# A change to a kernel

A Trainium2 kernel in raw Bass. Each change is traced through the code before it is run; then its result is given, and at the end why.

## The inputs

From the reference program:

~~~python
kernel_name = 'mk_adj_resnorm_d4_adj_r2_85d72c'
~~~

The reference program's inputs, by name, type and shape:

~~~text
x: float32 [8, 1024, 128]
adj: float32 [1024, 1024]
L0_gnn_g_w: float32 [257]
L0_gnn_g_b: float32 []
L0_gnn_weight: float32 [128, 128]
L0_gnn_bias: float32 [128]
L1_gnn_w: float32 [128, 128]
L1_gnn_a_src: float32 [128]
L1_gnn_a_dst: float32 [128]
L2_gnn_Theta1: float32 [640, 128]
L2_gnn_bias: float32 [128]
L3_gnn_weight_1: float32 [128, 128, 7]
~~~

## The kernel

This version passes the check below. Parts that the changes do not touch are left out, as marked.

~~~python
from contextlib import ExitStack
import concourse.bass as bass
from concourse import mybir
ALU = mybir.AluOpType
ACT = mybir.ActivationFunctionType
F32 = mybir.dt.float32
F32R = mybir.dt.float32r
BF16 = mybir.dt.bfloat16
U8 = mybir.dt.uint8
P = 128
S = 2
Q4 = 4
# ... lines 13 to 30 left out
):
    B, N, D = x.shape
    NB = N // P
# ... lines 34 to 51 left out
    with ctx:
# ... lines 53 to 68 left out
        r5, r5r = twice("r5", 2 * N)
        h_ext = sb("h_ext", [P, S, NB, D + 1])
        ident = sb("ident", [P, P])
        eps_t = sb("eps_t", [P, NB])
        half_t = sb("half_t", [P, NB])
        minus_t = sb("minus_t", [P, NB])
        w0 = sb("w0", [P, D + 2])
        w1 = sb("w1", [P, D + 2])
        a_sd = sb("a_sd", [P, 2])
        w_r = sb("w_r", [P, 1])
        gb = sb("gb", [P, 1])
        g_i = sb("g_i", [P, 1])
        bias0 = sb("bias0", [P, D])
        bias2 = sb("bias2", [P, D])
        w2 = sb("w2", [P, 3, D])
        w3 = sb("w3", [P, 4, D])
        s_j = sb("s_j", [P, NB, S, 1])
        x_sum = sb("x_sum", [P, S, 2])
        u_sb = sb("u_sb", [P, S])
        mix = sb("mix", [P, S, D])
        att_w_t = mix[:, 0, :]
        row = sb("row", [P, S, D])
        y_t = row
        dst_t = sb("dst_t", [P, S, P])
        shift_t = sb("shift_t", [P, S, P])
        unwanted = sb("unwanted", [P, N], BF16)
        e_sd = sb("e_sd", [P, B, NB, 2])
        e_d2 = sb("e_d2", [P, B, NB])
        e_d8 = sb("e_d8", [P, B, NB])
        top = sb("top", [P, NB])
        z_t = sb("z_t", [P, NB])
        m_t = sb("m_t", [P, NB])
        shift = sb("shift", [P, B, 2, NB])
        r_den = sb("r_den", [P, NB])
        stats = sb("stats", [P, 2, Q4, 6])
        stats1 = sb("stats1", [P, NB, 6])
        mv0 = sb("mv0", [P, NB, S, 2])
        mv1 = sb("mv1", [P, S, NB, 2])
        mv2 = sb("mv2", [P, NB, S, 2])
        mv3 = sb("mv3", [P, 2, Q4, 2])
        var_e = sb("var_e", [P, NB])
        neg_m = sb("neg_m", [P, NB])
        rs0 = sb("rs0", [P, NB, S])
        nm0 = sb("nm0", [P, NB, S])
        rs1 = sb("rs1", [P, S, NB])
# ... lines 114 to 117 left out
        RING = 5
        ring = ctx.enter_context(nc.psum_tensor("ring", [P, RING, 512], F32))
        att = ctx.enter_context(nc.psum_tensor("att", [P, 3, 512], F32))
        GROUPS = [(0, 3), (3, 3), (6, 2)]
        TILES = 4
        def pair_of(p):
            return xq[p // 2][:, :, 2 * (p % 2):2 * (p % 2) + 2, :]
# ... lines 125 to 163 left out
        assert sum(SQ_MAXIMA) == 4 * NB
        place, kinds = {}, []
        def unit(kind, *name):
            place[name] = len(kinds)
            kinds.append(kind)
        def unit_x(p, s):
            for half in range(2):
                unit("a", "x", p, s, half)
        def unit_v(p):
            for s in range(S):
                for g in range(3):
                    unit("d", "v", p, s, g)
        def unit_at(ib):
            for half in range(2):
                unit("d", "at", ib, half)
        def unit_turn(p, s):
            for half in range(2):
                unit("a", "turn", p, s, half)
        def unit_head(p, s):
            for g in range(3):
                unit("a", "head", p, s, g)
        for s in range(S):
# ... lines 186 to 194 stand in the diff
        unit("d", "row", 0, 0)
        unit("d", "row", 0, 1)
        for ib in range(2, NB):
            if ib + 1 < NB:
                unit_at(ib + 1)
            unit("d", "row", 0, ib)
            if ib >= NB - 3 and ib < NB - 1:
# ... lines 202 to 210 stand in the diff
                if ib == 2:
                    if p == PAIRS - 1:
                        unit("a", "shift", 1)
                    unit_turn(p - 1, 0)
                if ib == 3:
                    unit_head(p - 1, 0)
                if ib == 4:
                    unit("a", "dst", S * p - S)
                    unit_turn(p - 1, 1)
                    if p + 1 < PAIRS:
                        unit_x(p + 1, 0)
                if ib == 5:
                    unit_head(p - 1, 1)
                    if p + 1 < PAIRS:
                        unit_x(p + 1, 1)
                    if p > 1:
                        unit("a", "shift", S * p - 2 * S)
                if ib == 6:
                    unit("a", "dst", S * p - S + 1)
        for u in range(2 * NB):
            unit("d", "sq", u)
            if u == 0:
                unit("a", "shift", 3)
# ... lines 234 to 237 left out
            if u == 2:
                unit("a", "dst", B - 2)
                unit_head(PAIRS - 1, 1)
            if u == 3:
                unit("a", "dst", B - 1)
            if u in SQ_SHIFT:
                unit("a", "shift", SQ_SHIFT[u])
        for p in range(PAIRS):
            for t in range(NB // 2):
                unit("a", "t", p, t)
            for ib in range(NB):
                unit("d", "y", p, ib)
            if p == 0:
                unit("a", "shift", B - 1)
            for hop in range(2):
                for ib in range(NB):
                    unit("d", "h", p, hop, ib)
        for p in range(PAIRS):
            for half in range(2):
                for s in range(S):
                    unit("a", "ut", p, half, s)
                    if half == 0 and s == 0:
                        for t in range(NB // 2):
                            unit("a", "t3", p, t)
            for ib in range(NB):
                unit("d", "z", p, ib)
        for q in range(QUADS):
            for ib in range(NB):
                unit("d", "f", q, ib)
        order = [kinds[:u + 1].count(kinds[u]) for u in range(len(kinds))]
# ... lines 268 to 276 left out
        made = sem("made")
# ... lines 278 to 285 left out
        unit_ready = sem("unit_ready")
        freed = {"a": sem("freed_by_scalar"), "d": sem("freed_by_vector")}
# ... lines 288 to 293 left out
        dst_out = [sem(f"dst_out{b}") for b in range(B)]
# ... lines 295 to 329 left out
        def v_view(bank, n):
            return ring[:, bank, 0:n * (D + 2)].rearrange("p (k c) -> p k c", c=D + 2)
        @block.sync
        def _(sp):
            def load_x(p):
                for s in range(S):
                    sp.dma_start(pair_of(p)[:, :, s, :], x_v[S * p + s]).then_inc(x_in[p], 16)
            def keep_h(b):
                sp.wait_ge(freed["a"], order[place["head", b // S, b % S, 2]])
                sp.dma_start(h_kept[b], h_stage).then_inc(h_saved[b], 16)
            def dst_to_row(b):
                sp.wait_ge(freed["a"], order[place["dst", b]])
                sp.dma_start(dst_row[b].rearrange("(ib p) -> ib p", p=P), dst_t[0:NB, b % S, :]).then_inc(dst_out[b], 16)
            def spread_dst(b):
                sp.wait_ge(dst_out[b], 16)
# ... lines 345 to 349 left out
            def shift_to_row(b):
                sp.wait_ge(freed["a"], order[place["shift", b]])
                sp.dma_start(shift_row[b].rearrange("(k ib p) -> (k ib) p", p=P, k=2),
                             shift_t[0:2 * NB, b % S, :]).then_inc(shift_out[b], 16)
# ... lines 354 to 369 left out
            sp.wait_ge(unit_ready, place["row", 0, NB - 1] + 1)
# ... lines 371 to 379 left out
            sp.wait_ge(unit_ready, place["row", 1, NB - 1] + 1)
# ... lines 381 to 410 left out
            for ib in range(NB):
                sp.wait_ge(unit_ready, place["h", PAIRS - 1, 1, ib] + 1)
# ... lines 413 to 416 left out
            for ib in range(NB):
                sp.wait_ge(unit_ready, place["ut", PAIRS - 1, ib // 4, S - 1] + 1)
# ... lines 419 to 429 left out
        def _(pe):
            begun = [0]
            def bank(*name):
                u = place[name]
                if u >= RING:
                    pe.wait_ge(freed[kinds[u - RING]], order[u - RING])
                return u % RING
            def ready(ins, *name):
                assert begun[0] == place[name], (name, begun[0])
                begun[0] += 1
                ins.then_inc(unit_ready, 1)
            def transposes_x(p, s):
                if s == 0:
                    pe.wait_ge(x_in[p], 32)
                for half in range(2):
                    b = bank("x", p, s, half)
                    for k in range(4):
                        last = nc.tensor.transpose(ring[:, b, k * P:(k + 1) * P],
                                                   pair_of(p)[:, half * 4 + k, s, :], ident[:])
                    ready(last, "x", p, s, half)
            def transposes_adj(ib):
                pe.wait_ge(adj_in[ib], 16)
                for half in range(2):
                    b = bank("at", ib, half)
                    for k in range(4):
                        jb = half * 4 + k
                        last = nc.tensor.transpose(ring[:, b, k * P:(k + 1) * P],
                                                   staged(ib)[:, jb * P:(jb + 1) * P], ident[:])
                    ready(last, "at", ib, half)
            def values(p):
                for s in range(S):
                    pe.wait_ge(freed["a"], order[place["x", p, s, 1]])
                    for g, (b0, n) in enumerate(GROUPS):
                        b = bank("v", p, s, g)
                        for k in range(n):
# ... lines 465 to 489 stand in the diff
                if p == 0:
# ... lines 491 to 496 stand in the diff
                                         start=(jb == 0 and n == 0), stop=False)
# ... lines 498 to 504 stand in the diff
                ready(last, "row", p, ib)
            def turn(p, s):
                for half in range(2):
                    pe.wait_ge(norm0_done, 2 * p + half + 1)
                    b = bank("turn", p, s, half)
                    for k in range(4):
                        last = nc.tensor.transpose(ring[:, b, k * P:(k + 1) * P],
                                                   pair_of(p)[:, half * 4 + k, s, :], ident[:])
                    ready(last, "turn", p, s, half)
            def heads(p, s):
                pe.wait_ge(freed["a"], order[place["turn", p, s, 1]])
                for g, (b0, n) in enumerate(GROUPS):
                    b = bank("head", p, s, g)
                    for k in range(n):
                        last = nc.tensor.matmul(v_view(b, n)[:, k, :], x_th[:, (b0 + k) * P:(b0 + k + 1) * P],
                                                w1[:], start=True, stop=True)
                    ready(last, "head", p, s, g)
            def turn_dst(b):
                pe.wait_ge(freed["a"], order[place["head", b // S, b % S, 2]])
                u = bank("dst", b)
                ready(nc.tensor.transpose(ring[0:NB, u, 0:P], e_sd[:, b, :, 1], ident[:]), "dst", b)
            def turn_shift(b):
                pe.wait_ge(shift_ready, b + 1)
                u = bank("shift", b)
                ready(nc.tensor.transpose(ring[0:2 * NB, u, 0:P], shift[:, b, :, :].rearrange("p k n -> p (k n)"), ident[:]),
# ... lines 530 to 543 left out
            def square(u):
# ... lines 545 to 547 left out
                b = bank("sq", u)
# ... lines 549 to 554 left out
                ready(last, "sq", u)
# ... lines 556 to 560 left out
            def cheb_transposes(p):
                pe.wait_ge(norm1_done, S * p + S)
                for t in range(NB // 2):
                    b = bank("t", p, t)
                    for k in range(2):
                        for s in range(S):
                            last = nc.tensor.transpose(ring[:, b, (k * S + s) * P:(k * S + s + 1) * P],
                                                       pair_of(p)[:, 2 * t + k, s, :], ident[:])
                    ready(last, "t", p, t)
            def cheb_first(p, ib):
                if p == 0 and ib == 0:
                    pe.wait_ge(w2_ready, 1)
                pe.wait_ge(freed["a"], order[place["t", p, ib // 2]])
                b = bank("y", p, ib)
                ready(times_w(b, ib, w2[:, 0, :], True), "y", p, ib)
            def cheb_row(p, hop, ib):
                if p == 0 and hop == 0:
                    pe.wait_ge(a_lo_done, ib + 1)
                b = bank("h", p, hop, ib)
                for jb in range(NB):
                    if ib == 0:
                        before = place["y", p, jb] if hop == 0 else place["h", p, 0, jb]
                        pe.wait_ge(freed["d"], order[before])
# ... lines 584 to 586 left out
                ready(times_w(b, ib, w2[:, hop + 1, :], False), "h", p, hop, ib)
            def conv_transposes(p):
                pe.wait_ge(norm2_done, 2 * p + 2)
                for t in range(NB // 2):
                    b = bank("t3", p, t)
                    for k in range(2):
                        for s in range(S):
                            last = nc.tensor.transpose(ring[:, b, (k * S + s) * P:(k * S + s + 1) * P],
                                                       pair_of(p)[:, 2 * t + k, s, :], ident[:])
                    ready(last, "t3", p, t)
            def conv_hop(p, half, s):
# ... lines 598 to 602 left out
                b = bank("ut", p, half, s)
# ... lines 604 to 608 left out
                ready(last, "ut", p, half, s)
            def conv_products(p, ib):
                if ib == 0:
                    pe.wait_ge(freed["a"], order[place["ut", p, 1, S - 1]])
                b = bank("z", p, ib)
# ... lines 614 to 619 left out
                ready(last, "z", p, ib)
            def conv_last(q, ib):
                if q == 0:
                    pe.wait_ge(at_in[ib], 64)
                b = bank("f", q, ib)
                for jb in range(NB):
                    if ib == 0:
                        pe.wait_ge(freed["d"], order[place["z", 2 * q + 1, jb]])
                    for n, (a, lo) in enumerate(((at_hi, 0), (at_hi, 1), (at_lo, 0))):
                        last = nc.tensor.matmul(ring[:, b, :], a[:, jb, ib * P:(ib + 1) * P],
                                                zq(q, lo)[:, jb, :, :].rearrange("p s d -> p (s d)"),
                                                start=(jb == 0 and n == 0), stop=(jb == NB - 1 and n == 2))
                ready(last, "f", q, ib)
            pe.wait_ge(made, 1)
            for s in range(S):
                transposes_x(0, s)
            pe.wait_ge(w_in, 16 * 7)
# ... lines 637 to 649 stand in the diff
            relation_mix(0, 1)
            for ib in range(2, NB):
                if ib + 1 < NB:
                    transposes_adj(ib + 1)
                relation_hop(0, ib)
                relation_mix(0, ib)
                if ib >= NB - 3 and ib < NB - 1:
# ... lines 657 to 667 stand in the diff
                    relation_mix(p, ib)
                    if ib == 2:
                        if p == PAIRS - 1:
                            turn_shift(1)
                        turn(p - 1, 0)
                    if ib == 3:
                        if p == 1:
                            pe.wait_ge(wsd_done, 1)
                        heads(p - 1, 0)
                    if ib == 4:
                        turn_dst(S * p - S)
                        turn(p - 1, 1)
                        if p + 1 < PAIRS:
                            transposes_x(p + 1, 0)
                    if ib == 5:
                        heads(p - 1, 1)
                        if p + 1 < PAIRS:
# ... lines 685 to 740 left out
        def _(act):
            def copy_x(p, s):
                if p == 1 and s == 0:
                    act.wait_ge(mask_made, NB // 2 + 2)
                for half in range(2):
                    u = place["x", p, s, half]
                    act.wait_ge(unit_ready, u + 1)
                    nc.scalar.activation(x_t0(p)[:, s, half * HALF:(half + 1) * HALF], ring[:, u % RING, :], ACT.Copy,
                                         accum_out=x_sum[:, s, half:half + 1]).then_inc(freed["a"], 1)
            def value_high(p):
                for s in range(S):
                    for g, (b0, n) in enumerate(GROUPS):
                        u = place["v", p, s, g]
                        act.wait_ge(unit_ready, u + 1)
                        nc.scalar.activation(v_hi[:, b0:b0 + n, s, :], v_view(u % RING, n)[:, :, 0:D], ACT.Copy,
                                             scale=w_r[:, 0:1]).then_inc(v_hi_done, 1)
            def copy_small(to, n, *name):
                u = place[name]
                act.wait_ge(unit_ready, u + 1)
# ... lines 760 to 768 stand in the diff
                    act.wait_ge(unit_ready, u + 1)
                    nc.scalar.activation(at_hi[:, 4 * half:4 * half + 4, ib * P:(ib + 1) * P],
                                         ring[:, u % RING, :].rearrange("p (k c) -> p k c", k=4),
                                         ACT.Copy).then_inc(hi_done, 1)
            def norm0(p, half):
                act.wait_ge(nm0_ready, 2 * p + half + 1)
                for ib in range(4 * half, 4 * half + 4):
                    for s in range(S):
                        blk = pair_of(p)[:, ib, s, :]
                        last = nc.scalar.activation(blk, blk, ACT.Identity, bias=nm0[:, ib, s:s + 1],
                                                    scale=rs0[:, ib, s:s + 1])
                last.then_inc(norm0_done, 1)
            def copy_turn(p, s):
                if p == 0 and s == 0:
                    act.wait_ge(mask_made, NB)
                for half in range(2):
                    u = place["turn", p, s, half]
                    act.wait_ge(unit_ready, u + 1)
                    nc.scalar.activation(x_th[:, half * HALF:(half + 1) * HALF], ring[:, u % RING, :],
                                         ACT.Copy).then_inc(freed["a"], 1)
            def copy_heads(p, s):
# ... lines 790 to 792 left out
                for g, (b0, n) in enumerate(GROUPS):
                    u = place["head", p, s, g]
                    act.wait_ge(unit_ready, u + 1)
                    src = v_view(u % RING, n)
                    to = h_ext[:, s, b0:b0 + n, 0:D] if p == 0 else h_stage[:, b0:b0 + n, :]
                    nc.scalar.activation(to, src[:, :, 0:D], ACT.Copy)
                    nc.scalar.activation(e_sd[:, b, b0:b0 + n, :], src[:, :, D:D + 2], ACT.Copy).then_inc(freed["a"], 1)
            def copy_dst(b):
                u = place["dst", b]
                if b >= S:
                    act.wait_ge(dst_out[b - S], 16)
                act.wait_ge(unit_ready, u + 1)
                nc.scalar.activation(dst_t[0:NB, b % S, :], ring[0:NB, u % RING, 0:P], ACT.Copy).then_inc(freed["a"], 1)
            def copy_shift(b):
# ... lines 807 to 809 left out
                act.wait_ge(unit_ready, u + 1)
                nc.scalar.activation(shift_t[0:2 * NB, b % S, :], ring[0:2 * NB, u % RING, 0:P],
                                     ACT.Copy).then_inc(freed["a"], 1)
# ... lines 813 to 816 left out
            def norm1(b):
                p, s = b // S, b % S
                act.wait_ge(nm1_ready, b + 1)
                for ib in range(NB):
                    blk = pair_of(p)[:, ib, s, :]
# ... lines 822 to 824 left out
            def block_high(jb):
                act.wait_ge(block_ready[jb % 2], 16 * (jb // 2 + 1))
                nc.scalar.activation(block_hi(jb), block_in(jb), ACT.Copy).then_inc(block_hi_done, 1)
            def square_high(u):
                if u >= 2:
                    act.wait_ge(sq_saved[u % 2], 32 * (u // 2))
                act.wait_ge(unit_ready, place["sq", u] + 1)
                nc.scalar.activation(square_out(u, 0), ring[:, place["sq", u] % RING, :],
                                     ACT.Copy).then_inc(sq_hi_done, 1)
            def plain_high(n):
# ... lines 835 to 837 left out
                nc.scalar.activation(at_hi[:, :, n * P:(n + 1) * P], at_lo_plain[:, :, n * P:(n + 1) * P],
                                     ACT.Copy).then_inc(a_hi_done, 1)
            def copy_t(kind, p, t):
                u = place[kind, p, t]
                act.wait_ge(unit_ready, u + 1)
                nc.scalar.activation(x_t[:, 2 * t:2 * t + 2, :, :].rearrange("p k s d -> p (k s d)"),
                                     ring[:, u % RING, :], ACT.Copy).then_inc(freed["a"], 1)
            def high(p, k, ib):
# ... lines 846 to 851 left out
                act.wait_ge(unit_ready, u + 1)
                nc.scalar.activation(z(k, 0)[:, ib, :], ring[:, u % RING, 0:S * D], ACT.Copy).then_inc(z_hi_done, 1)
            def norm2(p, half):
                act.wait_ge(nm2_ready, 2 * p + half + 1)
                for ib in range(4 * half, 4 * half + 4):
                    for s in range(S):
                        blk = pair_of(p)[:, ib, s, :]
# ... lines 859 to 861 left out
            def x_high(p):
                if p == 0:
                    act.wait_ge(masked, NB * B)
                else:
                    act.wait_ge(unit_ready, place["ut", p - 1, 1, S - 1] + 1)
                nc.scalar.activation(x_split(0), pair_of(p), ACT.Copy).then_inc(x_hi_done, 1)
            def copy_u(p, half, s):
                u = place["ut", p, half, s]
                act.wait_ge(unit_ready, u + 1)
                nc.scalar.activation(u_t[:, s, half * HALF:(half + 1) * HALF], ring[:, u % RING, :],
                                     ACT.Copy).then_inc(freed["a"], 1)
            def conv_high(p, ib):
                u = place["z", p, ib]
                act.wait_ge(unit_ready, u + 1)
                nc.scalar.activation(zq(p // 2, 0)[:, ib, 2 * (p % 2):2 * (p % 2) + 2, :],
                                     ring[:, u % RING, :].rearrange("p (s c) -> p s c", s=S)[:, :, 0:D],
                                     ACT.Copy).then_inc(zq_hi_done, 1)
            col = g_w.rearrange("(n a) -> n a", a=1)
            act.dma_start(w0[:, 0:D], w_rel).then_inc(w_in, 16)
            act.dma_start(w0[:, D:D + 1], col[D:2 * D, :]).then_inc(w_in, 16)
            act.dma_start(w0[:, D + 1:D + 2], col[0:D, :]).then_inc(w_in, 16)
            act.dma_start(w_r[:], g_w[2 * D:2 * D + 1].partition_broadcast(P)).then_inc(w_in, 16)
            act.dma_start(gb[:], g_b.rearrange("(a b) -> a b", a=1)[0].partition_broadcast(P)).then_inc(w_in, 16)
            act.dma_start(bias0[:], b_rel.partition_broadcast(P)).then_inc(w_in, 16)
            act.dma_start(g_i[:], col[D:2 * D, :]).then_inc(w_in, 16)
            act.dma_start(w1[:, 0:D], w_att).then_inc(att_in, 16)
            act.dma_start(a_sd[:, 0:1], a_src.rearrange("(n a) -> n a", a=1)).then_inc(att_in, 16)
            act.dma_start(a_sd[:, 1:2], a_dst.rearrange("(n a) -> n a", a=1)).then_inc(att_in, 16)
            for s in range(S):
                copy_x(0, s)
            act.wait_ge(w_in, 16 * 7)
            value_high(0)
            u = place["wt",]
            act.wait_ge(unit_ready, u + 1)
            nc.scalar.activation(att_w_t, ring[:, u % RING, 0:P], ACT.Copy).then_inc(freed["a"], 1)
            act.wait_ge(freed["a"], order[u])
            act.sem_inc(wt_done, 1)
            copy_weighted(0)
            copy_small(w1[:, D:D + 2], 2, "wsd")
            act.wait_ge(freed["a"], order[place["wsd",]])
# ... lines 902 to 913 stand in the diff
                copy_turn(p - 1, 0)
                copy_heads(p - 1, 0)
                copy_dst(S * p - S)
                copy_turn(p - 1, 1)
                if p + 1 < PAIRS:
                    copy_x(p + 1, 0)
                copy_heads(p - 1, 1)
                if p + 1 < PAIRS:
                    copy_x(p + 1, 1)
                if p > 1:
                    copy_shift(S * p - 2 * S)
                copy_dst(S * p - S + 1)
                if p == PAIRS - 1:
                    block_high(0)
                    expo(0)
                    expo(1)
# ... lines 930 to 1004 left out
        def _(dve):
            count = [0]
            def link(ins):
                count[0] += 1
                ins.then_inc(step, 1)
                dve.wait_ge(step, count[0])
            def value_low(p):
                for s in range(S):
                    for g, (b0, n) in enumerate(GROUPS):
                        u = place["v", p, s, g]
                        src = v_view(u % RING, n)
                        dve.wait_ge(v_hi_done, p * 2 * 3 + s * 3 + g + 1)
                        nc.vector.scalar_tensor_tensor(
                            out=v_lo[:, b0:b0 + n, s, :], in0=src[:, :, 0:D], scalar=w_r[:, 0:1],
                            in1=v_hi[:, b0:b0 + n, s, :].bitcast(F32), op0=ALU.mult, op1=ALU.subtract)
                        nc.vector.tensor_copy(s_j[:, b0:b0 + n, s, :], src[:, :, D + 1:D + 2]).then_inc(freed["d"], 1)
            def mask_plain(n):
                dve.wait_ge(adj_in[n], 16)
                nc.vector.tensor_scalar(mask_n[:, n, :], staged(n), 0.0, FAR, ALU.is_le, ALU.mult).then_inc(mask_made, 1)
            def at_low(ib):
                for half in range(2):
                    dve.wait_ge(hi_done, 2 * ib + half + 1)
                    sl = (slice(None), slice(4 * half, 4 * half + 4), slice(ib * P, (ib + 1) * P))
                    nc.vector.tensor_tensor(at_lo[sl], ring[:, place["at", ib, half] % RING, :].rearrange("p (k c) -> p k c", k=4),
                                            at_hi[sl].bitcast(F32), ALU.subtract).then_inc(freed["d"], 1)
# ... lines 1030 to 1046 stand in the diff
                dve.wait_ge(unit_ready, u + 1)
                nc.vector.tensor_tensor(pair_of(p)[:, ib, :, :], ring[:, u % RING, 0:S * D].rearrange("p (s d) -> p s d", s=S),
                                        row[:], ALU.add).then_inc(freed["d"], 1)
                dve.wait_ge(freed["d"], order[u])
                for s in range(S):
                    last = nc.vector.bn_stats(stats[:, ib % 2, s, :], pair_of(p)[:, ib, s, :])
                link(last)
                if p > 0 and ib % 4 == 0:
                    dve.wait_ge(nm0_ready, 2 * (p - 1) + ib // 4 + 1)
                for s in range(S):
                    last = nc.vector.bn_aggr(mv0[:, ib, s, :], stats[:, ib % 2, s, :])
                last.then_inc(mv0_ready, 1)
            def maximum(b, b0, b1):
                if b0 == 0:
                    dve.wait_ge(dst_in[b % S], 16 * (b // S + 1))
                    nc.vector.tensor_scalar(e_d2[:, b, :], e_sd[:, b, :, 1], SLOPE, None, ALU.mult)
                    nc.vector.tensor_scalar(e_d8[:, b, :], e_sd[:, b, :, 1], 1.0 - SLOPE, None, ALU.mult)
                for ib in range(b0, b1):
                    count[0] += 1
                    nc.vector.tensor_tensor_reduce(unwanted[:], mask_n[:, ib, :], dst_bc(b % S), 1.0, 3 * FAR,
                                                   ALU.add, ALU.max, top[:, ib:ib + 1]).then_inc(step, 1)
# ... lines 1068 to 1070 left out
                src = e_sd[:, b, :, 0]
                link(nc.vector.tensor_tensor(z_t[:], src, top[:], ALU.add))
                link(nc.vector.scalar_tensor_tensor(out=m_t[:], in0=z_t[:], scalar=SLOPE, in1=z_t[:],
                                                    op0=ALU.mult, op1=ALU.max))
                nc.vector.tensor_tensor(shift[:, b, 0, :], src, m_t[:], ALU.subtract)
                nc.vector.scalar_tensor_tensor(out=shift[:, b, 1, :], in0=src, scalar=SLOPE, in1=m_t[:],
                                               op0=ALU.mult, op1=ALU.subtract).then_inc(shift_ready, 1)
            def scores(g):
# ... lines 1079 to 1083 left out
                nc.vector.scalar_tensor_tensor(out=pt(g), in0=shift_bc(b % S, 0), scalar=e_d8[:, b, jb:jb + 1],
                                               in1=shift_bc(b % S, 1), op0=ALU.add, op1=ALU.max).then_inc(leaky_done, 1)
                dve.wait_ge(leaky_done, g + 1)
                nc.vector.scalar_tensor_tensor(out=pt(g), in0=mask_t[:, jb, :], scalar=FAR, in1=pt(g),
                                               op0=ALU.mult, op1=ALU.add).then_inc(masked, 1)
            def attended(b):
                p, s = b // S, b % S
                dve.wait_ge(tile_free, NB * (b + 1))
                for k0, (b0, n) in enumerate(GROUPS):
                    src = att[:, k0, 0:n * (D + 1)].rearrange("p (k c) -> p k c", c=D + 1)
                    last = nc.vector.reciprocal(r_den[:, b0:b0 + n], src[:, :, D])
                link(last)
                for k0, (b0, n) in enumerate(GROUPS):
                    for k in range(n):
                        blk = pair_of(p)[:, b0 + k, s, :]
                        last = nc.vector.scalar_tensor_tensor(
                            out=blk, in0=att[:, k0, k * (D + 1):k * (D + 1) + D],
                            scalar=r_den[:, b0 + k:b0 + k + 1], in1=blk, op0=ALU.mult, op1=ALU.add)
                last.then_inc(att_free, 1)
            def attended_stats(b):
                p, s = b // S, b % S
                dve.wait_ge(att_free, b + 1)
                for ib in range(NB):
                    last = nc.vector.bn_stats(stats1[:, ib, :], pair_of(p)[:, ib, s, :])
                link(last)
# ... lines 1109 to 1117 left out
            def square_low(u):
                dve.wait_ge(sq_hi_done, u + 1)
                nc.vector.tensor_tensor(square_out(u, 1), ring[:, place["sq", u] % RING, :],
# ... lines 1121 to 1126 left out
            def low(p, k, ib):
# ... lines 1128 to 1132 left out
                nc.vector.tensor_tensor(z(k, 1)[:, ib, :], ring[:, u % RING, 0:S * D], z(k, 0)[:, ib, :].bitcast(F32),
                                        ALU.subtract).then_inc(freed["d"], 1)
            def chebyshev(p, ib):
                u = place["h", p, 1, ib]
                blk = pair_of(p)[:, ib, :, :].rearrange("p s d -> p (s d)")
                dve.wait_ge(unit_ready, u + 1)
                nc.vector.tensor_tensor(y_t[:], ring[:, u % RING, 0:S * D].rearrange("p (s d) -> p s d", s=S),
                                        bias2[:].unsqueeze(1).broadcast_to([P, S, D]), ALU.add).then_inc(freed["d"], 1)
                dve.wait_ge(freed["d"], order[u])
                link(nc.vector.scalar_tensor_tensor(out=blk, in0=y_t[:].rearrange("p s d -> p (s d)"), scalar=0.0,
                                                    in1=blk, op0=ALU.max, op1=ALU.add))
                for s in range(S):
                    last = nc.vector.bn_stats(stats[:, ib % 2, s, :], pair_of(p)[:, ib, s, :])
                link(last)
# ... lines 1147 to 1151 left out
            def x_low(p):
                dve.wait_ge(x_hi_done, p + 1)
                nc.vector.tensor_tensor(x_split(1), pair_of(p), x_split(0).bitcast(F32), ALU.subtract).then_inc(x_lo_done, 1)
            def conv_low(p, ib):
                u = place["z", p, ib]
                sl = (slice(None), ib, slice(2 * (p % 2), 2 * (p % 2) + 2), slice(None))
                src = ring[:, u % RING, :].rearrange("p (s c) -> p s c", s=S)
                dve.wait_ge(zq_hi_done, p * NB + ib + 1)
                nc.vector.tensor_tensor(zq(p // 2, 1)[sl], src[:, :, 0:D], zq(p // 2, 0)[sl].bitcast(F32), ALU.subtract)
                nc.vector.tensor_tensor(pair_of(p)[:, ib, :, :], src[:, :, D:2 * D], pair_of(p)[:, ib, :, :],
                                        ALU.add).then_inc(freed["d"], 1)
            def convolved(q, ib):
                u = place["f", q, ib]
                blk = xq[q][:, ib, :, :]
                dve.wait_ge(unit_ready, u + 1)
                nc.vector.tensor_tensor(blk, ring[:, u % RING, :].rearrange("p (s d) -> p s d", s=Q4), blk,
                                        ALU.add).then_inc(freed["d"], 1)
                dve.wait_ge(freed["d"], order[u])
                for s in range(Q4):
                    last = nc.vector.bn_stats(stats[:, ib % 2, s, :], xq[q][:, ib, s, :])
                link(last)
# ... lines 1173 to 1175 left out
            def norm3(q, ib):
                dve.wait_ge(rs3_ready, q * NB + ib + 1)
                for s in range(Q4):
                    blk = xq[q][:, ib, s, :]
                    last = nc.vector.tensor_scalar(blk, blk, mv3[:, ib % 2, s, 0:1], rs3[:, ib % 2, s:s + 1],
                                                   ALU.subtract, ALU.mult)
                last.then_inc(normed, 1)
            def cheb_weights():
                dve.wait_ge(theta_in, 16)
                th = theta_all
                nc.vector.tensor_tensor(w2[:, 1, :], th[:, 1, :], th[:, 3, :], ALU.add)
                link(nc.vector.tensor_tensor(w2[:, 0, :], th[:, 2, :], th[:, 4, :], ALU.add))
                link(nc.vector.tensor_tensor(w2[:, 2, :], th[:, 0, :], w2[:, 0, :], ALU.subtract))
                nc.vector.tensor_scalar(w2[:, 0, :], w2[:, 0, :], 2.0, None, ALU.mult).then_inc(w2_ready, 1)
            def conv_weights():
                dve.wait_ge(conv_in, 16)
                cv = conv_all.rearrange("p (o k) -> p k o", k=K_CONV)
                nc.vector.tensor_copy(w3[:, 1, :], cv[:, 0, :])
                for k, to in ((1, 3), (2, 0), (3, 2)):
                    last = nc.vector.tensor_tensor(w3[:, to, :], cv[:, k, :], cv[:, k + 3, :], ALU.add)
# ... lines 1196 to 1206 stand in the diff
            relation(0, 0)
            relation(0, 1)
            for ib in range(2, NB):
                if ib + 1 < NB:
                    mask_plain(ib + 1)
                    at_low(ib + 1)
# ... lines 1213 to 1218 stand in the diff
                else:
                    maximum(S * (p - 2), 0, 3)
                sums(p)
                relation(p, 0)
                relation(p, 1)
                if p == 1:
                    mask_turned(4)
                    mask_turned(5)
                else:
                    maximum(S * (p - 2), 3, 5)
                relation(p, 2)
                if p == 1:
                    mask_turned(6)
                    mask_turned(7)
                else:
                    maximum(S * (p - 2), 5, 7)
                relation(p, 3)
# ... lines 1236 to 1321 left out
        def _(pool):
            count = [0]
            tt = pool.tensor_tensor
            def link(ins):
                count[0] += 1
                ins.then_inc(pool_step, 1)
                pool.wait_ge(pool_step, count[0])
            def roots(mv, rs, nm, grid, done):
                tt(neg_m[:].rearrange("p (a b) -> p a b", b=grid), mv[:, :, :, 0],
                   minus_t[:].rearrange("p (a b) -> p a b", b=grid), ALU.mult)
                link(tt(var_e[:].rearrange("p (a b) -> p a b", b=grid), mv[:, :, :, 1],
                        eps_t[:].rearrange("p (a b) -> p a b", b=grid), ALU.add))
                link(tt(rs, var_e[:].rearrange("p (a b) -> p a b", b=grid),
                        half_t[:].rearrange("p (a b) -> p a b", b=grid), ALU.pow))
                link(tt(nm, neg_m[:].rearrange("p (a b) -> p a b", b=grid), rs, ALU.mult))
# ... lines 1337 to 1355 left out
            def save_at(jb):
                if jb == 0:
                    pool.wait_ge(freed["d"], order[place["at", NB - 1, 1]])
# ... lines 1359 to 1362 left out
            def save_square(u):
                jb, half = u // 2, u % 2
                pool.wait_ge(freed["d"], order[place["sq", u]])
# ... lines 1366 to 1368 left out
            pool.memset(ident[:], 0.0).then_inc(zeroed, 1)
            pool.wait_ge(zeroed, 1)
            pool.affine_select(out=ident[:], in_=ident[:], compare_op=ALU.not_equal, fill=1.0,
                               base=0, pattern=[[-1, P]], channel_multiplier=1).then_inc(made, 1)
# ... lines 1373 to 1375 left out
            link(pool.memset(minus_t[:], -1.0))
            for p in range(PAIRS):
# ... lines 1378 to 1382 left out
                if p == PAIRS - 2:
                    pool.wait_ge(unit_ready, place["row", p, NB - 1] + 1)
                    load_block(0)
            pool.wait_ge(unit_ready, place["row", PAIRS - 1, NB - 1] + 1)
            load_block(1)
            for u in range(2 * NB):
                if u % 2 == 1 and u // 2 + 2 < NB:
                    pool.wait_ge(unit_ready, place["sq", u] + 1)
# ... lines 1391 to 1396 left out
            pool.wait_ge(unit_ready, place["sq", 2 * NB - 1] + 1)
# ... lines 1398 to 1406 left out
            for n in range(QUADS * NB):
# ... lines 1408 to 1411 left out
                link(tt(var_e[:, 0:Q4], mv3[:, k, :, 1], eps_t[:, 0:Q4], ALU.add))
# ... lines 1413 to 1434 left out
~~~

## The check

Each version is built for the chip and then run in the instruction-level simulator with its race detector on. The run must end, and the outputs must be finite and agree with the reference within bounds. A version can fail by a data race, a semaphore race, a deadlock, NaN or inf, wrong values, a read of memory that it has not written, or a refusal by the build. The simulator fills memory that was never written with NaN and refuses most reads of bytes that still belong to an earlier tile.

## Change 1, to the kernel above

~~~diff
--- before.py
+++ after.py
@@ -186,9 +186,11 @@
             unit_x(0, s)
         unit_v(0)
         unit("a", "wt")
+        unit("d", "mix", 0)
         unit("a", "u", 0)
         unit("a", "wsd")
         unit_at(0)
+        unit("a", "turned", 0)
         unit_at(1)
         unit("d", "sum", 0)
         unit_at(2)
@@ -202,9 +204,11 @@
                 unit_x(1, ib - (NB - 3))
         for p in range(1, PAIRS):
             unit_v(p)
+            unit("d", "mix", p)
             unit("a", "u", p)
+            unit("a", "turned", p)
+            unit("d", "row", p, 0)
             unit("d", "sum", p)
-            unit("d", "row", p, 0)
             unit("d", "row", p, 1)
             for ib in range(2, NB):
                 unit("d", "row", p, ib)
@@ -465,25 +469,34 @@
                             last = nc.tensor.matmul(v_view(b, n)[:, k, :], x_t0(p)[:, s, (b0 + k) * P:(b0 + k + 1) * P],
                                                     w0[:], start=True, stop=True)
                         ready(last, "v", p, s, g)
+            def input_sums(p):
+                b = bank("mix", p)
+                pe.wait_ge(freed["a"], order[place["x", p, S - 1, 1]])
+                for s in range(S):
+                    for half in range(2):
+                        last = nc.tensor.matmul(ring[:, b, s * D:(s + 1) * D],
+                                                x_sum[:, s, half:half + 1].to_broadcast([P, P]), w0[:, 0:D],
+                                                start=(half == 0), stop=(half == 1))
+                ready(last, "mix", p)
             def weighted_inputs(p):
                 b = bank("u", p)
-                pe.wait_ge(freed["d"], order[place["v", p, S - 1, 2]])
-                for s in range(S):
-                    for jb in range(NB):
-                        last = nc.tensor.matmul(ring[:, b, s * P:(s + 1) * P], pair_of(p)[:, jb, s, :],
-                                                s_j[:, jb, s, :].to_broadcast([P, P]),
-                                                start=(jb == 0), stop=(jb == NB - 1))
+                for jb in range(NB):
+                    if jb % 3 == 0:
+                        pe.wait_ge(freed["d"], order[place["v", p, S - 1, jb // 3]])
+                    last = nc.tensor.matmul(ring[0:S, b, 0:S * D], s_j[:, jb, :, 0], pair_of(p)[:, jb, :, :],
+                                            start=(jb == 0), stop=(jb == NB - 1))
                 ready(last, "u", p)
-            def sums(p):
-                b = bank("sum", p)
+            def turn_weighted(p):
+                b = bank("turned", p)
                 pe.wait_ge(freed["a"], order[place["u", p]])
                 for s in range(S):
-                    for half in range(2):
-                        nc.tensor.matmul(ring[:, b, s * D:(s + 1) * D],
-                                         x_sum[:, s, half:half + 1].to_broadcast([P, P]), w0[:, 0:D],
-                                         start=(half == 0), stop=(half == 1))
+                    last = nc.tensor.transpose(ring[:, b, s * S:(s + 1) * S], dst_t[0:S, s, :], ident[0:S, 0:S])
+                ready(last, "turned", p)
+            def weighted_sums(p):
+                b = bank("sum", p)
+                pe.wait_ge(freed["a"], order[place["turned", p]])
                 for s in range(S):
-                    last = nc.tensor.matmul(ring[:, b, (S + s) * D:(S + s + 1) * D],
+                    last = nc.tensor.matmul(ring[:, b, s * D:(s + 1) * D],
                                             u_sb[:, s:s + 1].to_broadcast([P, P]), w0[:, 0:D], start=True, stop=True)
                 ready(last, "sum", p)
             def relation_hop(p, ib):
@@ -491,6 +504,8 @@
                     pe.wait_ge(freed["d"], order[place["at", ib, 1]])
                 b = bank("row", p, ib)
                 for jb in range(NB):
+                    if ib == 0 and jb % 3 == 0:
+                        pe.wait_ge(freed["d"], order[place["v", p, S - 1, jb // 3]])
                     for n, (a, v) in enumerate(((at_hi, v_hi), (at_hi, v_lo), (at_lo, v_hi))):
                         nc.tensor.matmul(ring[:, b, 0:S * D], a[:, jb, ib * P:(ib + 1) * P],
                                          v[:, jb, :, :].rearrange("p s d -> p (s d)"),
@@ -498,7 +513,7 @@
             def relation_mix(p, ib):
                 b = place["row", p, ib] % RING
                 if ib == 0:
-                    pe.wait_ge(freed["d"], order[place["sum", p]])
+                    pe.wait_ge(freed["d"], order[place["mix", p]])
                 for s in range(S):
                     last = nc.tensor.matmul(ring[:, b, s * D:(s + 1) * D], x_t0(p)[:, s, ib * P:(ib + 1) * P],
                                             mix[:, s, :], start=False, stop=(s == S - 1))
@@ -637,13 +652,15 @@
             values(0)
             pe.wait_ge(att_in, 48)
             ready(nc.tensor.transpose(ring[:, bank("wt"), 0:P], w1[:, 0:D], ident[:]), "wt")
+            input_sums(0)
             weighted_inputs(0)
             pe.wait_ge(wt_done, 1)
             ready(nc.tensor.matmul(ring[:, bank("wsd"), 0:2], att_w_t, a_sd[:], start=True, stop=True), "wsd")
             transposes_adj(0)
+            turn_weighted(0)
             transposes_adj(1)
             relation_hop(0, 0)
-            sums(0)
+            weighted_sums(0)
             transposes_adj(2)
             relation_hop(0, 1)
             relation_mix(0, 0)
@@ -657,11 +674,13 @@
                     transposes_x(1, ib - (NB - 3))
             for p in range(1, PAIRS):
                 values(p)
+                input_sums(p)
                 weighted_inputs(p)
                 relation_hop(p, 0)
-                sums(p)
+                turn_weighted(p)
+                relation_mix(p, 0)
                 relation_hop(p, 1)
-                relation_mix(p, 0)
+                weighted_sums(p)
                 relation_mix(p, 1)
                 for ib in range(2, NB):
                     relation_hop(p, ib)
@@ -760,9 +779,16 @@
                 nc.scalar.activation(to, ring[:, u % RING, 0:n], ACT.Copy).then_inc(freed["a"], 1)
             def copy_weighted(p):
                 u = place["u", p]
+                if p >= S:
+                    for b in range(S * p - 2 * S, S * p - S):
+                        act.wait_ge(dst_out[b], 16)
                 act.wait_ge(unit_ready, u + 1)
-                nc.scalar.activation(u_sb[:], ring[:, u % RING, 0:S * P].rearrange("p (s c) -> p s c", s=S)[:, :, 0],
+                nc.scalar.activation(dst_t[0:S, :, :].rearrange("p s c -> p (s c)"), ring[0:S, u % RING, 0:S * D],
                                      ACT.Copy).then_inc(freed["a"], 1)
+            def copy_turned(p):
+                u = place["turned", p]
+                act.wait_ge(unit_ready, u + 1)
+                nc.scalar.activation(u_sb[:], ring[:, u % RING, 0:S * S:S + 1], ACT.Copy).then_inc(freed["a"], 1)
             def at_high(ib):
                 for half in range(2):
                     u = place["at", ib, half]
@@ -902,12 +928,15 @@
             act.sem_inc(wsd_done, 1)
             for ib in range(NB):
                 at_high(ib)
+                if ib == 0:
+                    copy_turned(0)
                 if ib >= NB - 2:
                     copy_x(1, ib - (NB - 2))
             norm0(0, 0)
             for p in range(1, PAIRS):
                 value_high(p)
                 copy_weighted(p)
+                copy_turned(p)
                 norm0(p - 1, 1)
                 if p == PAIRS - 1:
                     copy_shift(1)
@@ -1030,17 +1059,22 @@
             def mask_turned(jb):
                 nc.vector.tensor_scalar(mask_t[:, jb, :], at_hi[:, jb, :].bitcast(F32), 0.0, None,
                                         ALU.is_le).then_inc(mask_t_made, 1)
+            def mixes(p):
+                u = place["mix", p]
+                dve.wait_ge(unit_ready, u + 1)
+                src = ring[:, u % RING, 0:S * D].rearrange("p (s d) -> p s d", s=S)
+                for t in range(S):
+                    nc.vector.scalar_tensor_tensor(out=mix[:, t, :], in0=src[:, t, :], scalar=g_i[:, 0:1],
+                                                   in1=ident[:], op0=ALU.mult, op1=ALU.add)
+                nc.vector.scalar_tensor_tensor(out=row[:], in0=src, scalar=gb[:, 0:1],
+                                               in1=bias0[:].unsqueeze(1).broadcast_to([P, S, D]),
+                                               op0=ALU.mult, op1=ALU.add).then_inc(freed["d"], 1)
             def sums(p):
                 u = place["sum", p]
+                dve.wait_ge(freed["d"], order[place["mix", p]])
                 dve.wait_ge(unit_ready, u + 1)
-                src = ring[:, u % RING, :].rearrange("p (k s d) -> p k s d", k=2, s=S)
-                for t in range(S):
-                    nc.vector.scalar_tensor_tensor(out=mix[:, t, :], in0=src[:, 0, t, :], scalar=g_i[:, 0:1],
-                                                   in1=ident[:], op0=ALU.mult, op1=ALU.add)
-                link(nc.vector.tensor_tensor(row[:], src[:, 1, :, :],
-                                             bias0[:].unsqueeze(1).broadcast_to([P, S, D]), ALU.add))
-                nc.vector.scalar_tensor_tensor(out=row[:], in0=src[:, 0, :, :], scalar=gb[:, 0:1],
-                                               in1=row[:], op0=ALU.mult, op1=ALU.add).then_inc(freed["d"], 1)
+                nc.vector.tensor_tensor(row[:], ring[:, u % RING, 0:S * D].rearrange("p (s d) -> p s d", s=S), row[:],
+                                        ALU.add).then_inc(freed["d"], 1)
                 dve.wait_ge(freed["d"], order[u])
             def relation(p, ib):
                 u = place["row", p, ib]
@@ -1196,11 +1230,12 @@
                 last.then_inc(w3_ready, 1)
             dve.wait_ge(w_in, 16 * 7)
             value_low(0)
+            dve.wait_ge(made, 1)
+            mixes(0)
             mask_plain(0)
             at_low(0)
             mask_plain(1)
             at_low(1)
-            dve.wait_ge(made, 1)
             sums(0)
             mask_plain(2)
             at_low(2)
@@ -1213,6 +1248,7 @@
                 relation(0, ib)
             for p in range(1, PAIRS):
                 value_low(p)
+                mixes(p)
                 if p == 1:
                     for jb in range(4):
                         mask_turned(jb)
~~~

### Trace

1. The hunks, in order.
   - Units for p = 0: "mix" added after "wt", "turned" added after at(0). Ring bank = place mod 5.
   - Units for p ≥ 1: "mix" and "turned" added; "row",p,0 now stands before "sum",p.
   - PE: `input_sums` (bank mix, reads x_sum, w0), `weighted_inputs` reshaped to [S, S*D], `turn_weighted` (reads dst_t), `weighted_sums` (reads u_sb).
   - PE: `relation_hop` gets freed["d"] waits for ib 0; `relation_mix` waits for "mix".
   - PE call order for p = 0 and p ≥ 1.
   - ACT: `copy_weighted` writes dst_t[0:2], `copy_turned` writes u_sb; both called.
   - DVE: `mixes` writes mix and row; `sums` adds into row.
   - DVE call order: `made` wait and `mixes(0)` move ahead of at_low(0); `mixes(p)` follows `value_low(p)`.

2. Does the PE keep unit order, as `assert begun[0] == place[name]` demands? For p = 0 the places are x 0-3, v 4-9, wt 10, mix 11, u 12, wsd 13, at0 14-15, turned 16, at1 17-18, sum 19, at2 20-21, row00 22. The PE calls are values, wt, input_sums, weighted_inputs, wsd, adj 0, turn_weighted, adj 1, hop (no ready), weighted_sums, adj 2, then hop and mix. These match. For p ≥ 1 the ready order is v, mix, u, turned, row0, sum, row1, which is also the unit order. The assertion holds.

3. Bank reuse. Mix (11) waits for unit 6 (v, "d"), u (12) for 7, wsd (13) for 8, turned (16) for 11 (mix, "d"), at1 (17) for 12 (u, "a"), sum (19) for 14, and row00 (22) for 17. Hop(0,0) is open in bank 2 while sum writes bank 4. With v starting at V in pair p, mix is V+6, row0 V+9, sum V+10 and row1 V+11: banks differ between the open groups, so a `start=True` in one does not clear bits of another. No collision follows from the banks.

4. The new matmuls and transposes. `weighted_inputs` has lhsT s_j[:, jb, :, 0], [128, 2], and rhs [128, 2, 128]; the output is ring[0:2, b, 0:256]. `turn_weighted` transposes dst_t[0:2, s, :] with ident[0:2, 0:2] into columns 2s..2s+1, fp32. `0:S * S:S + 1` picks columns 0 and 3: row 0 of block 0 and row 1 of block 1. That is the wanted diagonal. Its waits on v for jb 0, 3, 6 use groups 0, 1, 2 of s = 1, matching GROUPS (0,3), (3,3), (6,2), and s = 0 is freed earlier. The indexing closes.

5. Is dst_t shared safely? For p = 2, `copy_weighted` waits for dst_out[0] and [1]; for p = 3, for [2] and [3]. At p = 1 no dst copy has been made. A later `copy_dst` waits for a unit that the PE issues after `turn_weighted`, and TensorE matmuls complete in program order. u_sb is rewritten only after the later "turned", past the previous `weighted_sums`. This closes.

6. x_sum: `copy_x(1, 0)` waits for an x unit of pair 1, which the PE issues after `input_sums(0)`. Closed by `act.wait_ge(unit_ready, u + 1)`.

7. Who else owns the bytes that `mixes` writes? The kernel has `att_w_t = mix[:, 0, :]`. ACT writes it: `nc.scalar.activation(att_w_t, ring[:, u % RING, 0:P], ACT.Copy)`, after unit_ready ≥ 11. The PE reads it in the "wsd" matmul, after `pe.wait_ge(wt_done, 1)`. Does anything hold `mixes(0)` behind both?
   - Before the change the write to mix waited for unit "sum", which the PE issues after wsd; unit_ready past sum implied the wsd read, and with wt_done the ACT write.
   - Now `mixes(0)` waits for unit_ready ≥ 12. Unit 11 (mix) stands before u (12) and wsd (13).
   - `input_sums(0)` waits for unit 6 freed by DVE and for the x copies in freed["a"], not for the wt copy (unit 10).
   - DVE's other waits are w_in, v_hi_done (through `value_low(0)`) and made. ACT raises v_hi_done in `value_high(0)`, before the wt copy.
   - In the other direction, wsd's bank waits for unit 8 (v); nothing makes ACT or the PE wait for unit 11 before touching att_w_t.
   So the DVE write of mix[:, 0, :] is unordered with the ACT write and with the PE read. The Trainium skill's overview states that engines run in parallel and synchronize only through semaphores. Should DVE win, w1[:, D:D+2] is right but pair 0's mix holds the transposed weights; should it come between, wsd is wrong. This is a data race on the first pair.

8. The "d" count for p ≥ 1. The units give mix, row0, sum; let order[mix] = m, so row0 = m+1 and sum = m+2. DVE runs `mixes(p)` (m), the masks or maxima (no freed["d"]), `sums(p)` (the add makes the count m+1), then `relation(p, 0)`. `sums` ends with `dve.wait_ge(freed["d"], order[u])`, that is m+2. Could another increment arrive? freed["d"] is raised by DVE, and the next one is in `relation(p, 0)`, behind this wait. DVE therefore waits on itself at p = 1. For p = 0, at1 precedes sum and sum precedes row00 on both sides, so the first pair passes this point.

9. Row within `mixes` and `sums`: row is written, then read after `dve.wait_ge(freed["d"], order[place["mix", p]])`, so that same-engine read is ordered. The earlier pair's readers of mix are past, since DVE has already waited for row(p-1, 7).

10. Two faults stand. The self-wait of step 8 is certain but lies at p = 1, after the whole relation of pair 0. The unordered accesses of step 7 lie in the first pair and hold under every schedule, as no semaphore path joins them, so the race detector meets them sooner. The forecast is a data race on mix[:, 0, :] / att_w_t, with the hang of pair 1 the next candidate should the detector not stop the run there.

Verdict before the run: it fails with a data race (chance of passing: 2 in 100).

### Result

The version failed with a data race.

~~~text
RaceCondition: Single-core race (core 0)
WRITE(mix) without proper synchronization with prior op WRITE(mix) which is Activation instruction #21, but this WRITE is only synchronized with Activation instructions through #20.
Prior Instruction I-5884 : ACT Activation wait:S[unit_ready]>=11 out=[dt.float32@mix_set:[[256, 128], [1, 128]]] in=[dt.float32@ring_set:[[2560, 128], [1, 128]], 0, 1, 0] func=ActivationFunctionType.Copy  update:S[freed_by_scalar]++1
Current Instruction I-6903 : DVE TensorScalarPtr wait:S[unit_ready]>=12 out=[dt.float32@mix_set:[[256, 128], [1, 128]]] in=[dt.float32@ring_set+512:[[2560, 128], [1, 128]], dt.float32@g_i_set:[[1, 128], [1, 1]], dt.float32@ident_set:[[128, 128], [1, 128]]] op0=AluOpType.mult reverse0=False op1=AluOpType.add reverse1=False apply_transpose=False is_tensor_scalar_addr=False is_scalar_tensor_tensor=True is_tensor_tensor_scan=False negate_second_output=False 
~~~

## Trying a fix

Step 7 found it: Activation #21 is the `att_w_t` copy (`unit_ready>=11`), and the DVE write is `mixes(0)` (`unit_ready>=12`). The DVE must wait for "wsd", which follows `wt_done` and reads `att_w_t`. Step 8's self-wait needs "sum" before "row", p, 0 in units and PE calls.

~~~diff
--- before.py
+++ after.py
@@ -208,6 +208,6 @@
             unit("a", "u", p)
             unit("a", "turned", p)
+            unit("d", "sum", p)
             unit("d", "row", p, 0)
-            unit("d", "sum", p)
             unit("d", "row", p, 1)
             for ib in range(2, NB):
@@ -679,7 +679,7 @@
                 relation_hop(p, 0)
                 turn_weighted(p)
-                relation_mix(p, 0)
                 relation_hop(p, 1)
                 weighted_sums(p)
+                relation_mix(p, 0)
                 relation_mix(p, 1)
                 for ib in range(2, NB):
@@ -1232,4 +1232,5 @@
             value_low(0)
             dve.wait_ge(made, 1)
+            dve.wait_ge(unit_ready, place["wsd",] + 1)
             mixes(0)
             mask_plain(0)
~~~

The wait for count 14 orders `mixes(0)` behind the "wsd" read and, through `wt_done`, the ACT write; "wsd" needs only units that `value_low(0)` frees, so no cycle arises. For later pairs sum, row0 and row1 take V+9, V+10 and V+11, distinct banks, and the DVE frees sum before row0. The remaining risk is the new `dst_out` waits against the SP order in left-out lines, which likely hold. Chance of passing: 85 in 100.

The patched version passed the check.

The pass confirms both orders together; the pair-order hunks were not run alone, and the patched version was not run on a chip. The wait cures the fault but gives up the overlap of `mixes(0)` with u and wsd in pair 0. The forecast's "needs only units that `value_low(0)` frees" is false: wsd also has `pe.wait_ge(wt_done, 1)`, which ACT raises; still no cycle. Its `dst_out` remark guessed at left-out lines.

## Why change 1 failed

The deciding rule, from the Trainium skill's overview, is that engines run in parallel and synchronize only through semaphores. In the earlier passing kernel `sums` waited for unit "sum", which the PE issued after wsd, and wsd waited for `wt_done`; that protected the alias.

For the second fault, `order[u]` stands for unit u only if the engine frees its units in the listed order. Here the last wait of `sums` asked for a count that included row0, and the same engine frees row0 only behind that wait.

A chip is exposed too: a late ACT copy would leave weights in pair 0's mix, and a DVE write between copy and wsd would spoil wsd. Neither outcome was run, since the simulator stopped at the race.

The trace in hindsight. The forecast of a data race was right. Step 7 decided it: it followed the alias, placed unit 11 before wsd, and found no wait from DVE to the wt copy.

Step 8's second fault follows from the failing code, but the run stopped at the race, so this hang was not run. The patched version lacks it: `unit("d", "sum", p)` again precedes `unit("d", "row", p, 0)`, and the PE calls `weighted_sums(p)` before `relation_mix(p, 0)`. Step 7 rested on no left-out line; step 9's wait for row(p-1, 7) did for pairs after the first, since DVE's calls after `relation(p, 3)` are left out.

To carry over. When a write is moved earlier to wait on an earlier unit, list every alias of the buffer it writes and check that the waits in front of the write, taken together, still imply the alias's earlier writers and readers on other engines. Where a wait counts units by their listed order, check that the engine frees them in that same order.
